# A change to a kernel

A Trainium2 kernel in raw Bass. Each change is traced through the code before it is run; then its result is given, and at the end why.

## The inputs

The reference program's inputs, by name, type and shape:

~~~text
L0_attn_hidden_states: float32 [1, 1024, 256]
L0_attn_Wq: float32 [256, 256]
L0_attn_Wk: float32 [256, 64]
L0_attn_Wv: float32 [256, 64]
L0_attn_Wo: float32 [256, 256]
L0_ffn_gate_w: float32 [60, 256]
L0_ffn_shared_gate_w: float32 [1, 256]
L0_ffn_w13: float32 [60, 352, 256]
L0_ffn_w2: float32 [60, 256, 176]
L0_ffn_se_gate_up_w: float32 [1408, 256]
L0_ffn_se_down_w: float32 [256, 704]
L0_c: float32 [1, 256]
L0_wmod: float32 [256, 1536]
~~~

## The kernel

This version passes the check below. Parts that the changes do not touch are left out, as marked.

~~~python
import concourse.bass as bass
from concourse import mybir
from contextlib import ExitStack
def adaln_layer(nc, x_in, cos_in, sin_in, c_in, wmod_in, wqkv_in, wo_in, wr_in, segu_in, sedn_in,
                w13_in, w2_in, xdisp, ychoice, out):
    f32, bf16, i32, u32 = mybir.dt.float32, mybir.dt.bfloat16, mybir.dt.int32, mybir.dt.uint32
    ALU, ACT, AX = mybir.AluOpType, mybir.ActivationFunctionType, mybir.AxisListType
    S, D = x_in.shape
    P = 128
    NT, NC = S // P, D // P
    HD, NH, NG = 16, 16, 4
    HP = 32
    Q_PARTS, K_PARTS = "hhhmml", "hmlhmh"
    SR = 6 * HD
    SM = SR + 2
    QKV = (NH + 2 * NG) * HD
    NE, TOPK = 60, 4
    I13 = w13_in.shape[2] // NC
    I = I13 // 2
    IC = I // 2
    ISH = segu_in.shape[1] // 2
    SHH = ISH // 2
    NSC = (ISH + P - 1) // P
    SLAST = ISH - (NSC - 1) * P
    MAXOV = (S * TOPK) // P - 1
    EPS = 1e-5
    RING = 10
    LAPS = NE // RING
    BUFS = 5
    U = 2 * NG
    LEAD = NT + 1
    STEPS = U * NT
    Q_FILL, O_FILL = [4 * LEAD + 2], []
    fills = 4 * LEAD + 2
    for n in range(STEPS):
        half = 2 * (n + LEAD < STEPS)
        fills += half
        if n % NT == 2 and n > NT:
            fills += 1
            O_FILL.append(fills)
        if n % NT == NT - 1 and n < STEPS - 1:
            fills += 2
            Q_FILL.append(fills)
        fills += half
    EARLY = NT - 1
    AT_BANK, WO_BANK, H2_BANK = (4, 5, 5, 7), (7, 4, 4, 5), (5, 7, 7, 4)
    NB = xdisp.shape[0] // P
    POOL_TILES = (2, 5)
    RW = D + 1
    N_EMPTY = BUFS + 1
    ctx = ExitStack()
    with ctx:
        def sb(name, shape, dt=f32):
            return ctx.enter_context(nc.sbuf_tensor(name, shape, dt))
        def ps(name, shape):
            return ctx.enter_context(nc.psum_tensor(name, shape, f32))
        def sem(name):
            return ctx.enter_context(nc.semaphore(name))
        x = sb("x", [P, NT, D])
        xh = sb("xh", [P, NT, RW])
        hT = sb("hT", [P, NC, S])
        qkv = sb("qkv", [P, NT, QKV])
        QS = sb("QS", [P, NT, NH, SR], bf16)
        QT = sb("QT", [P, NH, S], bf16)
        KT = sb("KT", [P, NG, S], bf16)
        MS = sb("MS", [P, 2, 4, 4, 2], bf16)
        negm = sb("negm", [P, 2, 4, 4])
        SC = sb("SC", [P, 2048])
        VA = sb("VA", [P, NT, NG, HP])
        QSf = QS[:, :, :, :].rearrange("p t h c -> p (t h c)").bitcast(f32)
        PT = [QSf[:, 2048 * b:2048 * b + 2048].rearrange("p (j q) -> p j q", j=4) for b in range(3)]
        OT = sb("OT", [P, 512])
        MOD = sb("MOD", [P, 6, D])
        modc = sb("modc", [P, 6, NC])
        wide = sb("wide", [P, NC * 6 * D])
        wqkv = sb("wqkv", [P, NC, QKV])
        wo = sb("wo", [P, NC, D])
        wr = sb("wr", [P, NC, NE + 1])
        segu = sb("segu", [P, NC, 2 * ISH])
        sedn = sb("sedn", [P, NSC, D])
        w13 = sb("w13", [P, RING, NC * I13])
        w2 = sb("w2", [IC, RING, 2 * D])
        ident = sb("ident", [P, P])
        identb = sb("identb", [P, P], bf16)
        ones = sb("ones", [P, P])
        upper = sb("upper", [P, P], bf16)
        onesb = sb("onesb", [P, P], bf16)
        cosr = sb("cosr", [P, NT, 4])
        sinr = sb("sinr", [P, NT, 4])
        ccol = sb("ccol", [P, 4, NC])
        stats = sb("stats", [P, NT, 6])
        mv = sb("mv", [P, NT, 2])
        veps = sb("veps", [P, NT])
        mhalf = sb("mhalf", [P, NT])
        rstd = sb("rstd", [P, NT])
        mx = sb("mx", [P, 2, 4, 4, 2])
        rsum = sb("rsum", [P, 2, 4, 4])
        iota_i = sb("iota_i", [P, NE], i32)
        iotaf = sb("iotaf", [P, NE])
        place_i = sb("place_i", [P, TOPK, NT], u32)
        spare_i = sb("spare_i", [P, BUFS], u32)
        zero = sb("zero", [P, 2], u32)
        yplace = sb("yplace", [P, BUFS], u32)
        top = sb("top", [P, NT, 8])
        topi = sb("topi", [P, NT, 8], u32)
        topf = sb("topf", [P, NT, 8])
        sgate = sb("sgate", [P, 2, NT])
        slotk = sb("slotk", [P, NT * TOPK])
        sloti = sb("sloti", [P, NT * TOPK], u32)
        novi = sb("novi", [1, 1], i32)
        ovei = sb("ovei", [1, MAXOV + 1], i32)
        KS = SC[:, :].bitcast(bf16)[:, 0:NT * NG * (SM + 2)].rearrange("p (t g c) -> p t g c", t=NT, g=NG)
        crep = SC[:, 1600:1600 + NC * P].rearrange("p (c n) -> p c n", c=NC)
        rt = xh[:, :, :].rearrange("p t n -> p (t n)")[:, 0:16 * (NH + NG) * 4].rearrange("p (k t n) -> p k t n", k=4, t=4)
        small = wqkv[:, :, :].rearrange("p c n -> p (c n)")
        empty = SC[:, 0:BUFS * RW].rearrange("p (b n) -> p b n", b=BUFS)
        grid = NT * NE
        probs = SC[:, 0:grid].rearrange("p (t e) -> p t e", t=NT)
        slot = SC[:, grid:2 * grid].rearrange("p (t e) -> p t e", t=NT)
        mask = SC[:, :].bitcast(bf16)[:, 4 * grid:5 * grid].rearrange("p (t e) -> p t e", t=NT)
        gt = SC[:, 3 * grid:3 * grid + NE * (NT - 1)].rearrange("p (e k) -> p e k", e=NE)
        gtmp = OT[:, 0:2 * D].rearrange("p (k n) -> p k n", k=2)
        wog = wide[:, 0:NC * D].rearrange("p (c n) -> p c n", c=NC)
        AT = qkv[:, :, :].rearrange("p t n -> p (t n)")[:, 0:NT * D].rearrange("p (t n) -> p t n", t=NT)
        QTf = QT[:, :, :].rearrange("p h s -> p (h s)").bitcast(f32)
        SH = QTf[:, 0:NT * D].rearrange("p (t n) -> p t n", t=NT)
        OH = QTf[:, 2048:2048 + NT * TOPK * NE].rearrange("p (t k e) -> p t k e", t=NT, k=TOPK)
        PR = QTf[:, 4096:4096 + NT * TOPK * NE].rearrange("p (t k e) -> p t k e", t=NT, k=TOPK)
        h2T = QTf[:, 6144:6144 + NC * S].rearrange("p (c s) -> p c s", c=NC)
        rows3 = lambda v: v.rearrange("p (t n) -> p t n", t=NT)
        XC = [xh, rows3(QSf[:, 0:NT * RW]), rows3(QSf[:, NT * RW:2 * NT * RW]),
              rows3(qkv[:, :, :].rearrange("p t n -> p (t n)")[:, 0:NT * RW])]
        at = [0]
        def carve(rows, width, n):
            at[0] += width * n
            return [QSf[0:rows, at[0] - width * (n - b):at[0] - width * (n - b) + width] for b in range(n)]
        XG, YS, XGT = carve(P, RW, BUFS), carve(P, D, BUFS), carve(P, D, 2)
        SL, HS, HST = carve(P, I, 2), carve(P, I, 2), carve(IC, 2 * P, 2)
        wmod = wide[:, :].rearrange("p (c n) -> p c n", c=NC)
        shg = wide[:, 0:ISH]
        shh = [wide[:, ISH * (1 + b):ISH * (2 + b)] for b in range(2)]
        shT = wide[:, 3 * ISH:3 * ISH + NSC * P].rearrange("p (c n) -> p c n", c=NSC)
        ringf = w13[:, :, :].rearrange("p r n -> p (r n)")
        KTf = KT[:, :, :].rearrange("p h s -> p (h s)").bitcast(f32)
        YG = [v[:, TOPK * D * b:TOPK * D * (b + 1)].rearrange("p (k n) -> p k n", k=TOPK)
              for v, b in [(ringf, b) for b in range(NT - 2)] + [(KTf, 0), (KTf, 1)]]
        EP = [ps(f"EP{p}", [P, 2, 512]) for p in range(2)]
        M2 = ps("M2", [P, 2, 512])
        PV = ps("PV", [P, 512])
        M3 = ps("M3", [P, 512])
        BANK = [EP[0][:, 0], EP[0][:, 1], EP[1][:, 0], EP[1][:, 1], M2[:, 0], M2[:, 1], PV[:, :], M3[:, :]]
        MR = [BANK[4], BANK[5], BANK[7]]
        ld_x, ld_c, ld_rope, ld_mod = [sem("ld_x0"), sem("ld_x1")], sem("ld_c"), sem("ld_rope"), [sem("ld_mod0"), sem("ld_mod1")]
        ld_qkv, ld_wo, ld_wr, ld_sh = sem("ld_qkv"), sem("ld_wo"), sem("ld_wr"), sem("ld_sh")
        ld_w = [sem(f"ld_w{r}") for r in range(RING // 2)]
        empty_st, empty_ok = sem("empty_st"), sem("empty_ok")
        s_place, s_placed, s_xc, m_place = sem("s_place"), sem("s_placed"), sem("s_xc"), sem("m_place")
        s_ident, s_const, s_iota, s_pad, s_rstd, s_va, s_ks = (sem(n) for n in ("s_ident", "s_const", "s_iota", "s_pad", "s_rstd", "s_va", "s_ks"))
        s_ec, s_crep, s_mod, s_modev, s_modc, s_mod1 = (sem(n) for n in ("s_ec", "s_crep", "s_mod", "s_modev", "s_modc", "s_mod1"))
        s_var, s_h, s_tr, s_trev = (sem(n) for n in ("s_var", "s_h", "s_tr", "s_trev"))
        s_qkv, s_qkvev, s_rope, s_split, s_qz, s_qs, s_qa = (sem(n) for n in ("s_qkv", "s_qkvev", "s_rope", "s_split", "s_qz", "s_qs", "s_qa"))
        s_qk, s_qkd, s_qkA, s_qkD = (sem(n) for n in ("s_qk", "s_qkd", "s_qkA", "s_qkD"))
        m_fill, m_free, a_free, s_negm = sem("m_fill"), sem("m_free"), sem("a_free"), sem("s_negm")
        e_fill, e_done, pv_step = sem("e_fill"), sem("e_done"), sem("pv_step")
        s_at, s_atev, s_wog, s_ao, s_x1 = (sem(n) for n in ("s_at", "s_atev", "s_wog", "s_ao", "s_x1"))
        s_var2, s_h2, s_tr2, s_tr2ev = (sem(n) for n in ("s_var2", "s_h2", "s_tr2", "s_tr2ev"))
        s_lg, s_ld, s_pe, s_mask, s_rank, s_cnt, s_slot, s_disp = (sem(n) for n in ("s_lg", "s_ld", "s_pe", "s_mask", "s_rank", "s_cnt", "s_slot", "s_disp"))
        s_gate, s_up, s_silu, s_shh, s_shtr, s_shT, s_dn, s_sh = (sem(n) for n in ("s_gate", "s_up", "s_silu", "s_shh", "s_shtr", "s_shT", "s_dn", "s_sh"))
        xg_ld, y_st = [sem(f"xg_ld{b}") for b in range(BUFS)], [sem(f"y_st{b}") for b in range(BUFS)]
        m_xt, m_xtev, m_gu, m_silu, m_h, m_ht, m_htev, m_y, m_yev = (sem(f"m_{n}") for n in ("xt", "xtev", "gu", "silu", "h", "ht", "htev", "y", "yev"))
        o_ld = sem("o_ld")
        s_yg = [sem(f"s_yg{t}") for t in range(NT)]
        s_acc, s_fin, out_st, dv, s_xm, s_base, s_finp, s_weighted, s_raw = sem("s_acc"), sem("s_fin"), sem("out_st"), sem("dv"), sem("s_xm"), sem("s_base"), sem("s_finp"), sem("s_weighted"), sem("s_raw")
        block = ctx.enter_context(nc.Block())
        def q_unit(n):
            return divmod(n, 2)
        QK = [(0, True, 0), (0, False, 0), (0, False, 2), (0, True, 2)] + [(0, False, j) for j in range(4, NH, 2)] + \
             [(1, False, 0), (1, False, 2), (1, True, 2)] + [(1, False, j) for j in range(4, NH, 2)]
        QK_FIRST, QK_H1 = 4, 10
        QK_DVE = (1, True, 0)
        tt0, tt1 = slice(0, NT // 2), slice(NT // 2, NT)
        q0, q1 = (qkv[:, tt, 0:NH * HD].rearrange("p t (h d) -> p t h d", d=HD) for tt in (tt0, tt1))
        def q0_part(c, i=None):
            o = HD * (Q_PARTS.index(c) if i is None else i)
            return QS[:, tt0, :, o:o + HD]
        def q1_part(c):
            return QS[:, tt1, :, HD * Q_PARTS.index(c):HD * Q_PARTS.index(c) + HD]
        def qk_evac(item, bank):
            h, is_k, j = item
            rows = SM if is_k else SR
            return ((KT if is_k else QT)[0:rows, j:j + 2, 512 * h:512 * h + 512],
                    bank[0:rows, :].bitcast(bf16).rearrange("p (j s) -> p j s", j=2))
        @block.sync
        def _(sp):
            wm = wmod_in.rearrange("(c p) n -> p c n", p=P)
            for h in range(2):
                sp.dma_start(x[:, 4 * h:4 * h + 4, :],
                             x_in[512 * h:512 * h + 512, :].rearrange("(t p) d -> p t d", p=P)).then_inc(ld_x[h], 16)
                if h == 0:
                    sp.dma_start(ccol[:, 0, :], c_in).then_inc(ld_c, 16)
                    sp.dma_start(wmod[:, :, 0:2 * D], wm[:, :, 0:2 * D]).then_inc(ld_mod[0], 16)
            sp.dma_start(wqkv[:, :, :], wqkv_in.rearrange("(c p) n -> p c n", p=P)).then_inc(ld_qkv, 16)
            sp.dma_start(cosr[:, :, :], cos_in).then_inc(ld_rope, 16)
            sp.dma_start(sinr[:, :, :], sin_in).then_inc(ld_rope, 16)
            sp.dma_start(wmod[:, :, 2 * D:6 * D], wm[:, :, 2 * D:6 * D]).then_inc(ld_mod[1], 16)
            sp.dma_start(wo[:, :, :], wo_in.rearrange("(c p) n -> p c n", p=P)).then_inc(ld_wo, 16)
            sp.dma_start(wr[:, :, :], wr_in.rearrange("(c p) n -> p c n", p=P)).then_inc(ld_wr, 16)
            sp.dma_start(segu[:, :, :], segu_in.rearrange("(c p) n -> p c n", p=P)).then_inc(ld_sh, 16)
            sp.dma_start(sedn[:, 0:NSC - 1, :],
                         sedn_in[0:(NSC - 1) * P, :].rearrange("(c p) n -> p c n", p=P)).then_inc(ld_sh, 16)
            sp.dma_start(sedn[0:SLAST, NSC - 1, :], sedn_in[(NSC - 1) * P:ISH, :]).then_inc(ld_sh, 16)
            def load_pair(e, k):
                sp.dma_start(w13[:, k:k + 2, :], w13_in[bass.ds(e, 2), :, :].rearrange("e p n -> p e n")).then_inc(ld_w[k // 2], 16)
                sp.dma_start(w2[:, k:k + 2, :], w2_in[bass.ds(e, 2), :, :].rearrange("e p n -> p e n")).then_inc(ld_w[k // 2], 16)
            for k in range(0, RING, 2):
                load_pair(k, k)
            sp.wait_ge(empty_ok, 2)
            full = NB - NB % BUFS
            for b in range(BUFS):
                sp.dma_start(xdisp[0:full * P, :].rearrange("(a b p) n -> b p a n", b=BUFS, p=P)[b],
                             empty[:, b, :].unsqueeze(1).to_broadcast([P, full // BUFS, RW])).then_inc(empty_st, 16)
            sp.dma_start(xdisp[full * P:, :].rearrange("(b p) n -> p b n", p=P), empty[:, 0:NB - full, :]).then_inc(empty_st, 16)
            def load_rows(e, b):
                sp.dma_start(XG[b], xdisp[bass.ds(e * P, P), :]).then_inc(xg_ld[b], 16)
            def expert(e, k, weights, rows):
                if weights and k % 2 == 0:
                    sp.wait_ge(m_y, e - 2)
                    load_pair(e + 6, (k + 6) % RING)
                if rows:
                    sp.wait_ge(m_xt, e + 1)
                    sp.wait_ge(m_place, e + 1)
                    load_rows(e + BUFS, k % BUFS)
            def overflow_weights(b, done):
                x = sp.value_load(ovei[0:1, bass.ds(b, 1)], min_val=0, max_val=NE - 1)
                sp.dma_start(w13[:, 0, :], w13_in[bass.ds(x, 1), :, :].rearrange("e p n -> p (e n)")).then_inc(done, 16)
                sp.dma_start(w2[:, 0, :], w2_in[bass.ds(x, 1), :, :].rearrange("e p n -> p (e n)")).then_inc(done, 16)
# ... lines 237 to 271 left out
        def _(pool):
# ... lines 273 to 312 left out
            for h in range(2):
# ... lines 314 to 316 left out
                pool.wait_ge(s_tr2, 2 * h + 2)
                pool.tensor_tensor(xh[:, tt, 0:D], xh[:, tt, 0:D], MOD[:, 4:5, :].to_broadcast([P, 4, D]), ALU.mult).then_inc(s_xm, 1)
                pool.wait_ge(s_xm, 2 * h + 1)
                pool.tensor_tensor(xh[:, tt, 0:D], xh[:, tt, 0:D], MOD[:, 3:4, :].to_broadcast([P, 4, D]), ALU.add).then_inc(s_xm, 1)
            pool.wait_ge(s_at, NT // 2)
            for k in range(TOPK):
# ... lines 323 to 328 left out
            for t in range(NT):
                if t == 2:
                    pool.wait_ge(s_slot, 2)
                for k in range(TOPK):
                    i = t * TOPK + k
                    pool.indirect_dma_start(out=xdisp, out_offset=bass.IndirectOffsetOnAxis(ap=sloti[:, i:i + 1], axis=0),
                                            in_=XC[k][:, t, :], in_offset=None).then_inc(s_disp, 16)
            pool.wait_ge(s_sh, EARLY)
            pool.tensor_tensor(x[:, 0:EARLY, :], x[:, 0:EARLY, :], SH[:, 0:EARLY, :], ALU.add).then_inc(s_base, 1)
            def send(e, b, ld, n, sent):
                pool.wait_ge(ld, n)
                if sent is not None:
                    pool.wait_ge(y_st[b], sent)
                pool.tensor_tensor(yplace[:, b:b + 1], XG[b][:, D:RW].bitcast(u32), zero[:, 0:1], ALU.add).then_inc(m_place, 1)
                pool.wait_ge(m_place, e + 1)
                pool.wait_ge(m_yev, e + 1)
                pool.tensor_tensor(zero[:, 1:2], zero[:, 0:1], zero[:, 0:1], ALU.add)
                pool.indirect_dma_start(out=ychoice, out_offset=bass.IndirectOffsetOnAxis(ap=yplace[:, b:b + 1], axis=0),
                                        in_=YS[b], in_offset=None).then_inc(y_st[b], 16)
            for e in range(BUFS):
                send(e, e, xg_ld[e], 16, None)
            with pool.Fori(1, NE // BUFS) as o:
                for b in range(BUFS):
# ... lines 352 to 358 left out
            for n, t in enumerate(POOL_TILES):
                pool.wait_ge(s_weighted, TOPK * (n + 1))
                for k in range(TOPK):
                    ins = pool.tensor_tensor(x[:, t, :], x[:, t, :], YG[t][:, k, :], ALU.add)
                    if k < TOPK - 1:
                        ins.then_inc(s_acc, 1)
# ... lines 365 to 367 left out
        def _(act):
            act.wait_ge(ld_c, 16)
            nc.scalar.activation(ccol[:, 1, :], ccol[:, 0, :], ACT.Exp, scale=-1.0).then_inc(s_ec, 1)
            def modulated(dst, bank, tp, k):
                for c in range(NC):
                    ins = nc.scalar.activation(dst[:, c, 256 * tp:256 * tp + 256].rearrange("p (t n) -> p t n", t=2),
                                               bank.rearrange("p (t c n) -> p t c n", t=2, c=NC)[:, :, c, :], ACT.Identity,
                                               scale=modc[:, k + 1, c:c + 1], bias=modc[:, k, c:c + 1])
                return ins
            act.wait_ge(s_modc, 1)
            def rows_T1(tp):
                act.wait_ge(s_tr, tp + 1)
                modulated(hT, BANK[3 + tp], tp, 0).then_inc(s_trev, 1)
# ... lines 381 to 400 left out
            for b in range(2):
                nc.scalar.activation(MOD[:, 2 + 2 * b:4 + 2 * b, :], BANK[4 + b].rearrange("p (b n) -> p b n", b=2), ACT.Copy).then_inc(s_modev, 1)
            nc.scalar.activation(modc[:, 3:5, :], BANK[3][:, 2 * NC:4 * NC].rearrange("p (k c) -> p k c", k=2), ACT.Copy).then_inc(s_modev, 1)
            for n, item in enumerate(QK):
                if n == QK_FIRST - 1:
# ... lines 406 to 418 left out
            def take_max(u):
                g, qh = q_unit(u)
                for i in range(2):
                    f = Q_FILL[u] - 1 + i
                    act.wait_ge(m_fill, f)
                    src = MR[(f - 1) % 3][SR:SM, :].bitcast(bf16).rearrange("p (j s) -> p j s", j=2)
                    nc.scalar.activation(QT[SR:SM, 4 * g + 2 * i:4 * g + 2 * i + 2, 512 * qh:512 * qh + 512], src, ACT.Copy).then_inc(a_free, 1)
            def attention_T(tp):
                act.wait_ge(s_at, tp + 1)
                for c in range(NC):
                    ins = nc.scalar.activation(hT[:, c, 256 * tp:256 * tp + 256].rearrange("p (t n) -> p t n", t=2),
                                               BANK[AT_BANK[tp]].rearrange("p (t c n) -> p t c n", t=2, c=NC)[:, :, c, :], ACT.Copy)
                ins.then_inc(s_trev, 1)
            def rows_T2(tp):
                act.wait_ge(s_tr2, tp + 1)
                modulated(h2T, BANK[H2_BANK[tp]], tp, 3).then_inc(s_tr2ev, 1)
            def row_copies(h):
                act.wait_ge(s_xm, 2 * h + 2)
                tt = slice(4 * h, 4 * h + 4)
                for k in range(1, TOPK):
                    ins = nc.scalar.activation(XC[k][:, tt, 0:D], xh[:, tt, 0:D], ACT.Copy)
                ins.then_inc(s_xc, 1)
            def router_exp(h):
                act.wait_ge(s_ld, h + 1)
                tt = slice(4 * h, 4 * h + 4)
                nc.scalar.activation(probs[:, tt, :], probs[:, tt, :], ACT.Exp).then_inc(s_pe, 1)
            take_max(0)
            for n in range(STEPS):
                for p in range(2):
                    if p == 1 and n % NT == 1 and n > NT:
                        u = n // NT - 1
                        act.wait_ge(pv_step, NT * (u + 1))
                        if u:
                            act.wait_ge(m_fill, O_FILL[u - 1])
                        nc.scalar.activation(OT[:, :], PV[:, :], ACT.Copy).then_inc(s_atev, 1)
                    if p == 1 and n % NT == NT - 1 and n < STEPS - 1:
                        take_max(n // NT + 1)
                    act.wait_ge(e_fill, 2 * n + p + 1)
                    if n >= 3 and p == 0:
                        act.wait_ge(pv_step, n - 2)
                    nc.scalar.activation(PT[n % 3][:, 2 * p:2 * p + 2, :], EP[p][:, :, :], ACT.Exp, scale=HD ** -0.5).then_inc(e_done, 1)
                if n == STEPS - 5:
                    attention_T(0)
                    attention_T(1)
            act.wait_ge(pv_step, STEPS)
            act.wait_ge(m_fill, O_FILL[U - 2])
            nc.scalar.activation(OT[:, :], PV[:, :], ACT.Copy).then_inc(s_atev, 1)
            act.wait_ge(s_mod1, 1)
            rows_T2(0)
            rows_T2(1)
# ... lines 469 to 478 left out
            def shared_evac(t):
                act.wait_ge(s_shtr, t + 1)
                if t:
                    act.wait_ge(s_dn, t)
                nc.scalar.activation(shT[:, 0:4, :], BANK[4].rearrange("p (c n) -> p c n", c=4), ACT.Copy)
                nc.scalar.activation(shT[:, 4, :], BANK[5][:, 0:P], ACT.Copy)
                nc.scalar.activation(shT[0:SLAST, 5, :], BANK[5][0:SLAST, P:2 * P], ACT.Copy).then_inc(s_shT, 1)
            def shared_silu(t):
                act.wait_ge(s_gate, t + 1)
                if t:
                    act.wait_ge(s_shh, t)
                nc.scalar.activation(shg.rearrange("p (a n) -> p a n", a=2), EP[0][:, :, 0:SHH], ACT.Silu).then_inc(s_silu, 1)
# ... lines 491 to 499 left out
            def silu(e, b, first=False):
                act.wait_ge(m_gu, e + 1)
                if not first:
                    act.wait_ge(m_h, e - 1)
                nc.scalar.activation(SL[b], BANK[b][:, 0:I], ACT.Silu).then_inc(m_silu, 1)
# ... lines 505 to 528 left out
        def _(dve):
            count = [0]
            def then(ins):
                count[0] += 1
                ins.then_inc(dv, 1)
                dve.wait_ge(dv, count[0])
            def statistics(h, var_sem):
                for t in range(4 * h, 4 * h + 4):
                    ins = nc.vector.bn_stats(stats[:, t, :], x[:, t, :])
                then(ins)
                for t in range(4 * h, 4 * h + 4):
                    ins = nc.vector.bn_aggr(mv[:, t, :], stats[:, t, :])
                then(ins)
                nc.vector.tensor_scalar(veps[:, 4 * h:4 * h + 4], mv[:, 4 * h:4 * h + 4, 1], EPS, None, ALU.add).then_inc(var_sem, 1)
            def normalise(h, done):
                for t in range(4 * h, 4 * h + 4):
                    ins = nc.vector.tensor_scalar(xh[:, t, 0:D], x[:, t, :], mv[:, t, 0:1], rstd[:, t:t + 1], ALU.subtract, ALU.mult)
                ins.then_inc(done, 1)
            dve.wait_ge(s_ec, 1)
            then(nc.vector.tensor_scalar(ccol[:, 2, :], ccol[:, 1, :], 1.0, None, ALU.add))
            then(nc.vector.reciprocal(ccol[:, 2, :], ccol[:, 2, :]))
            then(nc.vector.tensor_tensor(ccol[:, 3, :], ccol[:, 0, :], ccol[:, 2, :], ALU.mult))
            dve.wait_ge(s_const, 1)
            for c in range(NC):
                ins = nc.vector.tensor_scalar(crep[:, c, :], ones[:, :], ccol[:, 3, c:c + 1], None, ALU.mult)
            ins.then_inc(s_crep, 1)
            for h in range(2):
                dve.wait_ge(ld_x[h], 16)
                statistics(h, s_var)
            for h in range(2):
                dve.wait_ge(s_rstd, h + 1)
                normalise(h, s_h)
                if h == 0:
                    dve.wait_ge(s_mod, 1)
                    nc.vector.tensor_copy(modc[:, 0, :], BANK[0][:, 0:NC])
                    nc.vector.tensor_scalar(modc[:, 1, :], BANK[0][:, NC:2 * NC], 1.0, None, ALU.add).then_inc(s_modc, 1)
            dve.wait_ge(ld_rope, 32)
            dve.wait_ge(s_tr, NT // 2)
            for h in range(2):
                tt = slice(4 * h, 4 * h + 4)
                dve.wait_ge(s_qkvev, 4 * h + 4)
                pr = qkv[:, tt, 0:(NH + NG) * HD].rearrange("p t (h i two) -> p t h i two", h=NH + NG, two=2)
                a, b = pr[:, :, :, 0:4, 0], pr[:, :, :, 0:4, 1]
                cs = [w[:, tt, :].unsqueeze(2).to_broadcast([P, 4, NH + NG, 4]) for w in (cosr, sinr)]
                R = [rt[:, k].rearrange("p t (h i) -> p t h i", i=4) for k in range(4)]
                nc.vector.tensor_tensor(R[0], a, cs[0], ALU.mult)
                nc.vector.tensor_tensor(R[1], b, cs[1], ALU.mult)
                nc.vector.tensor_tensor(R[2], a, cs[1], ALU.mult)
                then(nc.vector.tensor_tensor(R[3], b, cs[0], ALU.mult))
                nc.vector.tensor_tensor(a, R[0], R[1], ALU.subtract)
                nc.vector.tensor_tensor(b, R[2], R[3], ALU.add).then_inc(s_rope, 1)
                dve.wait_ge(s_rope, h + 1)
                if h:
                    dve.wait_ge(s_qz, 3)
                    nc.vector.tensor_tensor(q0_part("l"), q0, q0_part("m"), ALU.subtract).then_inc(s_split, 1)
                kk = qkv[:, tt, NH * HD:(NH + NG) * HD].rearrange("p t (h d) -> p t h d", d=HD)
                part = lambda i: KS[:, tt, :, HD * i:HD * i + HD]
                first = {c: part(K_PARTS.index(c)) for c in "hml"}
                then(nc.vector.tensor_copy(first["h"], kk))
                then(nc.vector.tensor_tensor(kk, kk, first["h"], ALU.subtract))
                then(nc.vector.tensor_copy(first["m"], kk))
                then(nc.vector.tensor_tensor(first["l"], kk, first["m"], ALU.subtract))
                for i in range(3, 6):
                    ins = nc.vector.tensor_copy(part(i), first[K_PARTS[i]])
                ins.then_inc(s_ks, 1)
                if h == 0:
                    dve.wait_ge(s_qz, 1)
                    nc.vector.tensor_tensor(q0, q0, q0_part("h"), ALU.subtract).then_inc(s_qz, 1)
            dve.wait_ge(s_qkd, 1)
            dst, src = qk_evac(QK_DVE, BANK[6])
            nc.vector.tensor_copy(dst, src).then_inc(s_qkD, 1)
            ring, taken = [0], [0]
            def take():
                ring[0] += 1
                taken[0] += 1
                dve.wait_ge(m_fill, ring[0])
                return MR[(ring[0] - 1) % 3]
            def row_max(k, heads):
                u, s = divmod(k, NT)
                for j in heads:
                    src = take()
                    nc.vector.reduce_max(mx[:, u % 2, s // 2, j, s % 2:s % 2 + 1], src, AX.X).then_inc(m_free, 1)
            def minus_max(u):
                dve.wait_ge(m_free, taken[0])
                m, part = negm[:, u % 2], MS[:, u % 2]
                then(nc.vector.tensor_reduce(out=m, in_=mx[:, u % 2], axis=AX.X, op=ALU.max, negate=True))
                then(nc.vector.tensor_copy(part[:, :, :, 0], m))
                nc.vector.tensor_tensor(part[:, :, :, 1], m, part[:, :, :, 0], ALU.subtract).then_inc(s_negm, 1)
            def take_output(u):
                g, qh = q_unit(u)
                bank = take()
                if u == U - 1:
                    bank = BANK[4]
                o = bank.rearrange("p (t j c) -> p t j c", t=4, j=4)
                then(nc.vector.reciprocal(rsum[:, u % 2], o[:, :, :, HD]))
                nc.vector.tensor_tensor(AT[:, 4 * qh:4 * qh + 4, 4 * HD * g:4 * HD * (g + 1)].rearrange("p t (j d) -> p t j d", j=4),
                                        o[:, :, :, 0:HD], rsum[:, u % 2].unsqueeze(3).to_broadcast([P, 4, 4, HD]), ALU.mult).then_inc(m_free, 1)
            for k in range(LEAD):
                row_max(k, (2, 3, 0, 1))
                if k % NT == NT - 1:
                    minus_max(k // NT)
            ring[0] += 2
            dve.wait_ge(s_modev, 3)
            nc.vector.tensor_scalar(MOD[:, 4, :], MOD[:, 4, :], 1.0, None, ALU.add)
            nc.vector.tensor_scalar(modc[:, 4, :], modc[:, 4, :], 1.0, None, ALU.add).then_inc(s_mod1, 1)
            for k in (2, 5):
                g0 = gtmp[:, 0, :]
                g1 = gtmp[:, 1, :]
                nc.vector.tensor_scalar(g0, MOD[:, k, :], 0.0, 2.0, ALU.is_ge, ALU.mult)
                then(nc.vector.scalar_tensor_tensor(out=g1, in0=MOD[:, k, :], scalar=-1.0, in1=MOD[:, k, :], op0=ALU.mult, op1=ALU.max))
                then(nc.vector.tensor_scalar(g1, g1, 0.25, None, ALU.max))
                then(nc.vector.scalar_tensor_tensor(out=MOD[:, k, :], in0=g0, scalar=-1.0, in1=g1, op0=ALU.add, op1=ALU.mult))
            dve.wait_ge(ld_wo, 16)
            nc.vector.tensor_tensor(wog[:, :, :], wo[:, :, :], MOD[:, 2:3, :].to_broadcast([P, NC, D]), ALU.mult).then_inc(s_wog, 1)
            for n in range(STEPS):
                k = n + LEAD
                if k < STEPS:
                    row_max(k, (2, 3))
                if n % NT == 2 and n > NT:
                    take_output(n // NT - 1)
                if n % NT == NT - 1 and n < STEPS - 1:
                    ring[0] += 2
                if k < STEPS:
                    row_max(k, (0, 1))
                    if k % NT == NT - 1:
                        minus_max(k // NT)
            def second_norm(h):
                for tp in (2 * h, 2 * h + 1):
                    dve.wait_ge(s_ao, tp + 1)
                    nc.vector.tensor_tensor(x[:, 2 * tp:2 * tp + 2, :], x[:, 2 * tp:2 * tp + 2, :],
                                            BANK[WO_BANK[tp]].rearrange("p (t n) -> p t n", t=2), ALU.add).then_inc(s_x1, 1)
                dve.wait_ge(s_x1, 2 * h + 2)
                statistics(h, s_var2)
                dve.wait_ge(s_rstd, h + 3)
                normalise(h, s_h2)
            def shared_mul(t):
                dve.wait_ge(s_silu, t + 1)
                dve.wait_ge(s_up, t + 1)
                if t >= 2:
                    dve.wait_ge(s_shtr, t - 1)
                nc.vector.tensor_tensor(shh[t % 2].rearrange("p (a n) -> p a n", a=2), shg.rearrange("p (a n) -> p a n", a=2),
                                        EP[1][:, :, 0:SHH], ALU.mult).then_inc(s_shh, 1)
            def shared_out(t):
                dve.wait_ge(s_dn, t + 1)
                nc.vector.scalar_tensor_tensor(out=SH[:, t, :], in0=BANK[6 + t % 2][:, 0:D], scalar=sgate[:, 0, t:t + 1],
                                               in1=MOD[:, 5, :], op0=ALU.mult, op1=ALU.mult).then_inc(s_sh, 1)
            lg = BANK[6][:, 0:NT * (NE + 1)].rearrange("p (t e) -> p t e", t=NT)
            sm = small
            mxl, sml = sm[:, 0:NT], sm[:, NT:2 * NT]
            def router(h):
                tt = slice(4 * h, 4 * h + 4)
                wide4 = lambda v: v[:, tt].unsqueeze(2).to_broadcast([P, 4, NE])
                dve.wait_ge(s_lg, h + 1)
                then(nc.vector.reduce_max(mxl[:, tt], lg[:, tt, 0:NE], AX.X))
                nc.vector.tensor_copy(sgate[:, 1, tt], lg[:, tt, NE])
                nc.vector.tensor_tensor(probs[:, tt, :], lg[:, tt, 0:NE], wide4(mxl), ALU.subtract).then_inc(s_ld, 1)
                dve.wait_ge(s_pe, 2 * h + 1)
                then(nc.vector.reduce_sum(sml[:, tt], probs[:, tt, :], AX.X))
                then(nc.vector.reciprocal(sml[:, tt], sml[:, tt]))
                then(nc.vector.tensor_tensor(probs[:, tt, :], probs[:, tt, :], wide4(sml), ALU.mult))
                if h:
                    shared_mul(0)
                for t in range(4 * h, 4 * h + 4):
                    ins = nc.vector.max(top[:, t, :], probs[:, t, :])
                then(ins)
                for t in range(4 * h, 4 * h + 4):
                    ins = nc.vector.max_index(topi[:, t, :], top[:, t, :], probs[:, t, :])
                then(ins)
                then(nc.vector.tensor_copy(topf[:, tt, :], topi[:, tt, :]))
                for t in range(4 * h, 4 * h + 4):
                    ins = nc.vector.tensor_tensor(OH[:, t], iotaf[:, :].unsqueeze(1).to_broadcast([P, TOPK, NE]),
                                                  topf[:, t, 0:TOPK].unsqueeze(2).to_broadcast([P, TOPK, NE]), ALU.is_equal)
                then(ins)
                nc.vector.tensor_reduce(out=mask[:, tt, :], in_=OH[:, tt].rearrange("p t k e -> p t e k"), axis=AX.X, op=ALU.max).then_inc(s_mask, 1)
            dve.wait_ge(empty_st, 16 * N_EMPTY)
            dve.wait_ge(s_iota, 2)
            second_norm(0)
            take_output(U - 1)
            router(0)
            second_norm(1)
            router(1)
            then(nc.vector.tensor_scalar(sgate[:, 1, :], sgate[:, 0, :], 1.0, None, ALU.add))
            then(nc.vector.reciprocal(sgate[:, 0, :], sgate[:, 1, :]))
            shared_mul(1)
            cnt, nov, inc, off, base = (sm[:, 64 * (k + 1):64 * (k + 1) + NE] for k in range(5))
            thr = sm[:, 400:400 + NT - 1]
            nc.vector.tensor_scalar(thr, iotaf[:, 1:NT], float(P), None, ALU.mult)
            then(nc.vector.tensor_scalar(base, iotaf[:, :], float(P), None, ALU.mult))
            dve.wait_ge(s_rank, 1)
            rank = BANK[7][:, 0:NT * NE].rearrange("p (t e) -> p t e", t=NT)
            nc.vector.tensor_copy(cnt, BANK[6][:, 0:NE]).then_inc(s_cnt, 1)
            dve.wait_ge(s_cnt, 1)
            then(nc.vector.tensor_tensor(gt, cnt.unsqueeze(2).to_broadcast([P, NE, NT - 1]),
                                         thr.unsqueeze(1).to_broadcast([P, NE, NT - 1]), ALU.is_gt))
            then(nc.vector.reduce_sum(nov, gt, AX.X))
            then(nc.vector.tensor_tensor_scan(inc, ones[:, 0:NE], nov, 0.0, ALU.mult, ALU.add))
            then(nc.vector.tensor_tensor(off, inc, nov, ALU.subtract))
            then(nc.vector.tensor_scalar(off, off, float(P), float(P * (NE - 1)), ALU.mult, ALU.add))
            then(nc.vector.tensor_tensor(off, off, base, ALU.subtract))
            nc.vector.scalar_tensor_tensor(out=slot[:, :, :], in0=rank, scalar=float(P), in1=off.unsqueeze(1).to_broadcast([P, NT, NE]),
                                           op0=ALU.is_ge, op1=ALU.mult)
            then(nc.vector.tensor_tensor(probs[:, :, :], rank, base.unsqueeze(1).to_broadcast([P, NT, NE]), ALU.add))
            then(nc.vector.tensor_tensor(slot[:, :, :], slot[:, :, :], probs[:, :, :], ALU.add))
            for a, b in ((0, 2), (2, NT)):
                k = slice(TOPK * a, TOPK * b)
                then(nc.vector.tensor_tensor(PR[:, a:b], OH[:, a:b], slot[:, a:b, :].unsqueeze(2).to_broadcast([P, b - a, TOPK, NE]), ALU.mult))
                then(nc.vector.reduce_sum(slotk[:, k], PR[:, a:b].rearrange("p t k e -> p (t k) e"), AX.X))
                nc.vector.tensor_copy(sloti[:, k], slotk[:, k]).then_inc(s_slot, 1)
                if a == 0:
                    shared_mul(2)
                    shared_out(0)
            nc.vector.tensor_scalar(novi[0:1, 0:1], inc[0:1, NE - 1:NE], 1.0, None, ALU.max)
            ove = PR.rearrange("p t k e -> p (t k) e")[0:1, 0:MAXOV]
            then(nc.vector.tensor_tensor(ove, inc[0:1, :].unsqueeze(1).to_broadcast([1, MAXOV, NE]),
                                         iotaf[0:1, 0:MAXOV].unsqueeze(2).to_broadcast([1, MAXOV, NE]), ALU.is_le))
            then(nc.vector.reduce_sum(slotk[0:1, 0:MAXOV], ove, AX.X))
            nc.vector.tensor_scalar(ovei[0:1, 0:MAXOV], slotk[0:1, 0:MAXOV], float(NE - 1), None, ALU.min).then_inc(s_slot, 1)
            shared_out(1)
            for t in range(3, EARLY):
                shared_mul(t)
                shared_out(t - 1)
            def hidden_T(e1, b):
                dve.wait_ge(m_ht, e1)
                nc.vector.tensor_copy(HST[b], BANK[4 + b][0:IC, 0:2 * P]).then_inc(m_htev, 1)
            def rows_T(e1, b):
                dve.wait_ge(m_xt, e1)
                nc.vector.tensor_copy(XGT[b], BANK[2 + b][:, 0:D]).then_inc(m_xtev, 1)
            def hidden(e1, b):
                dve.wait_ge(m_silu, e1)
                nc.vector.tensor_tensor(HS[b], SL[b], BANK[b][:, I:2 * I], ALU.mult).then_inc(m_h, 1)
            def result(e, k, sent):
                dve.wait_ge(m_y, e + 1)
                if sent is not None:
                    dve.wait_ge(y_st[k % BUFS], sent)
                nc.vector.tensor_tensor(YS[k % BUFS], BANK[6 + k % 2][:, 0:D], MOD[:, 5, :], ALU.mult).then_inc(m_yev, 1)
            def expert(e, k, prev, nxt):
                if prev:
                    hidden_T(e, 1 - k % 2)
                if nxt:
                    rows_T(e + 2, 1 - k % 2)
                hidden(e + 1, k % 2)
# ... lines 770 to 772 left out
            for k in range(RING):
                expert(k, k, prev=k > 0, nxt=k > 0)
                if k >= 2:
                    result(k - 2, k - 2, 16 * ((k - 2) // BUFS) if k - 2 >= BUFS else None)
            with dve.Fori(1, LAPS - 1) as o:
                for k in range(RING):
# ... lines 779 to 794 left out
            def combine(tiles):
                for t in tiles:
                    dve.wait_ge(s_yg[t], 16)
                for k in range(TOPK):
                    for t in tiles:
                        ins = nc.vector.scalar_tensor_tensor(out=x[:, t, :], in0=YG[t][:, k, :], scalar=top[:, t, k:k + 1],
                                                             in1=x[:, t, :], op0=ALU.mult, op1=ALU.add)
                        if k == TOPK - 1:
                            ins.then_inc(s_fin, 1)
                    if k < TOPK - 1:
                        then(ins)
# ... lines 806 to 809 left out
            for t in range(EARLY, NT):
                shared_out(t)
                dve.wait_ge(s_sh, t + 1)
                then(nc.vector.tensor_tensor(x[:, t, :], x[:, t, :], SH[:, t, :], ALU.add))
            combine((3, 4))
            combine((6,))
            combine((7,))
        @block.tensor
        def _(pe):
            mm, tr = nc.tensor.matmul, nc.tensor.transpose
            I_ = ident[:, :]
            def transpose_tiles(src, bank, tp):
                for t in range(2):
                    for c in range(NC):
                        o = (t * NC + c) * P
                        ins = tr(bank[:, o:o + P], src[:, 2 * tp + t, c * P:(c + 1) * P], I_)
                return ins
            def mod_columns(k, bank):
                for m in range(2):
                    for d in range(NC):
                        for c in range(NC):
                            o = (k + m) * D + d * P
                            at = (2 * (k > 0) + m) * NC + d
                            ins = mm(bank[:, at:at + 1], wmod[:, c, o:o + P], ccol[:, 3, c:c + 1], start=c == 0, stop=c == NC - 1)
                return ins
# ... lines 835 to 838 left out
            def rows_T1(tp):
                pe.wait_ge(s_h, tp // 2 + 1)
                transpose_tiles(xh, BANK[3 + tp], tp).then_inc(s_tr, 1)
            rows_T1(0)
            rows_T1(1)
            pe.wait_ge(ld_qkv, 16)
            pe.wait_ge(s_modc, 1)
            for t in range(NT):
                if t == 2:
                    rows_T1(2)
                    rows_T1(3)
                pe.wait_ge(s_trev, max(t // 2 + 1, t - 3))
                for c in range(NC):
                    ins = mm(BANK[(7 + t) % 8][:, 0:QKV], hT[:, c, t * P:(t + 1) * P], wqkv[:, c, :], start=c == 0, stop=c == NC - 1)
# ... lines 853 to 859 left out
            def transpose_qk(item, bank, done):
                h, is_k, j = item
                b = bank.bitcast(bf16)
                for i in range(2):
                    for t in range(4):
                        src = (KS[:, 4 * h + t, j + i, 0:SM] if is_k else QS[:, 4 * h + t, j + i, :])
                        o = (4 * i + t) * P
                        ins = tr(b[0:SM if is_k else SR, o:o + P], src, identb[:, :])
                ins.then_inc(done, 1)
            def transpose_later(n):
                if n == QK_H1:
                    pe.wait_ge(s_qa, 2)
                pe.wait_ge(s_qkA, n - 3)
                transpose_qk(QK[n], BANK[n % 4], s_qk)
# ... lines 874 to 876 left out
            for n in range(QK_FIRST):
# ... lines 878 to 880 left out
                if n == 3:
                    pe.wait_ge(s_modev, 3)
                transpose_qk(QK[n], BANK[n], s_qk)
            pe.wait_ge(s_ks, 2)
# ... lines 885 to 888 left out
            def fill(taker):
                n = len(took)
                took.append(taker)
                if n >= 3:
                    pe.wait_ge(took[n - 3], took[:n - 2].count(took[n - 3]))
                return MR[n % 3]
            def scores_for_max(k, heads):
                u, s = divmod(k, NT)
                g, qh = q_unit(u)
                q0 = (4 * qh + s // 2) * P
                for j in heads:
                    mm(fill(m_free), QT[0:SR, 4 * g + j, q0:q0 + P], KT[0:SR, g, 512 * (s % 2):512 * (s % 2) + 512], start=True, stop=True).then_inc(m_fill, 1)
            def transpose_max(u):
                pe.wait_ge(s_negm, u + 1)
                for i in range(2):
                    b = fill(a_free).bitcast(bf16)
                    for j in range(2):
                        for t in range(4):
                            o = (4 * j + t) * P
                            ins = tr(b[SR:SM, o:o + P], MS[:, u % 2, t, 2 * i + j, :], identb[:, :])
                    ins.then_inc(m_fill, 1)
            def transpose_output(u):
                pe.wait_ge(s_atev, u + 1)
                b = fill(m_free)
                if u == U - 1:
                    b = BANK[4]
                for t in range(4):
                    ins = tr(b[:, t * P:(t + 1) * P], OT[:, t * P:(t + 1) * P], I_)
                ins.then_inc(m_fill, 1)
            def scores(n, p):
                u, tt = divmod(n, NT)
                g, qh = q_unit(u)
                if n:
                    pe.wait_ge(e_done, 2 * (n - 1) + p + 1)
                for i in range(2):
                    j = 2 * p + i
                    ins = mm(EP[p][:, i, :], KT[0:SM, g, tt * P:(tt + 1) * P], QT[0:SM, 4 * g + j, 512 * qh:512 * qh + 512], start=True, stop=True)
                ins.then_inc(e_fill, 1)
            def output(n):
                u, tt = divmod(n, NT)
                g, qh = q_unit(u)
                pe.wait_ge(e_done, 2 * n + 2)
                if tt == 0 and u:
                    pe.wait_ge(s_atev, u)
                for j in range(4):
                    ins = mm(PV[HP * j:HP * j + HP, :], VA[:, tt, g, :], PT[n % 3][:, j, :], start=tt == 0, stop=tt == NT - 1)
                ins.then_inc(pv_step, 1)
            def attention_T(tp):
                transpose_tiles(AT, BANK[AT_BANK[tp]], tp).then_inc(s_at, 1)
            def project(tp):
                pe.wait_ge(s_wog, 1)
                pe.wait_ge(s_trev, NT // 2 + tp + 1)
                for t in range(2):
                    for c in range(NC):
                        ins = mm(BANK[WO_BANK[tp]][:, t * D:(t + 1) * D], hT[:, c, (2 * tp + t) * P:(2 * tp + t + 1) * P],
                                 wog[:, c, :], start=c == 0, stop=c == NC - 1)
                ins.then_inc(s_ao, 1)
            def rows_T2(tp):
                pe.wait_ge(s_h2, tp // 2 + 1)
                transpose_tiles(xh, BANK[H2_BANK[tp]], tp).then_inc(s_tr2, 1)
            LATER = {0: (4, 5), 1: (6, 7), 2: (8, 9), 4: (10, 11), 5: (12, 13), 6: (14, 15), 7: (16, 17), 8: (18,)}
            for k in range(LEAD):
# ... lines 951 to 957 left out
            pe.wait_ge(s_va, 2)
            for n in range(STEPS):
                k = n + LEAD
                u = n // NT
                if n % NT == 0:
                    pe.wait_ge(a_free, 2 * u + 2)
                scores(n, 0)
                if k < STEPS:
                    scores_for_max(k, (2, 3))
                if n % NT == 2 and n > NT:
                    transpose_output(u - 1)
                if n % NT == NT - 1 and n < STEPS - 1:
                    transpose_max(u + 1)
                scores(n, 1)
                if k < STEPS:
                    scores_for_max(k, (0, 1))
                if n:
                    output(n - 1)
                if n == STEPS - 5:
                    pe.wait_ge(m_free, took.count(m_free))
                    attention_T(0)
                    attention_T(1)
                if n in (STEPS - 4, STEPS - 3):
                    project(n - STEPS + 4)
            rows_T2(0)
            rows_T2(1)
            output(STEPS - 1)
            transpose_output(U - 1)
            def logits(tiles):
                for t in tiles:
                    pe.wait_ge(s_tr2ev, t // 2 + 1)
                    for c in range(NC):
                        ins = mm(BANK[6][:, t * (NE + 1):(t + 1) * (NE + 1)], h2T[:, c, t * P:(t + 1) * P], wr[:, c, :],
                                 start=c == 0, stop=c == NC - 1)
                return ins
            def shared_half(t, part, a):
                for c in range(NC):
                    o = part * ISH + a * SHH
                    ins = mm(EP[part][:, a, 0:SHH], h2T[:, c, t * P:(t + 1) * P], segu[:, c, o:o + SHH], start=c == 0, stop=c == NC - 1)
                return ins
            def shared_in(t, part, done):
                if t:
                    pe.wait_ge(s_shh if part else s_silu, t)
                shared_half(t, part, 0)
                shared_half(t, part, 1).then_inc(done, 1)
# ... lines 1003 to 1019 left out
            def ranks():
                pe.wait_ge(s_mask, 2)
                for t in range(NT):
                    for s in range(t):
                        mm(BANK[7][:, t * NE:(t + 1) * NE], onesb[:, :], mask[:, s, :], start=s == 0, stop=False)
                    mm(BANK[7][:, t * NE:(t + 1) * NE], upper[:, :], mask[:, t, :], start=t == 0, stop=True)
                for t in range(NT):
                    ins = mm(BANK[6][:, 0:NE], onesb[:, :], mask[:, t, :], start=t == 0, stop=t == NT - 1)
                ins.then_inc(s_rank, 1)
            def shared_T(t):
                pe.wait_ge(s_shh, t + 1)
                if t:
                    pe.wait_ge(s_shT, t)
                for c in range(NSC):
                    w = P if c < NSC - 1 else SLAST
                    ins = tr(BANK[4 + c // 4][0:w, (c % 4) * P:(c % 4 + 1) * P], shh[t % 2][:, c * P:c * P + w], I_)
                ins.then_inc(s_shtr, 1)
            def shared_down(t):
                pe.wait_ge(s_shT, t + 1)
                if t >= 2:
                    pe.wait_ge(s_sh, t - 1)
                else:
                    pe.wait_ge((s_cnt, s_slot)[t], 1)
                for c in range(NSC):
                    w = P if c < NSC - 1 else SLAST
                    ins = mm(BANK[6 + t % 2][:, 0:D], shT[0:w, c, :], sedn[0:w, c, :], start=c == 0, stop=c == NSC - 1)
                ins.then_inc(s_dn, 1)
# ... lines 1047 to 1060 left out
            def rows(b, q, ld, n):
                pe.wait_ge(ld, n)
                for c in range(NC):
                    ins = tr(BANK[2 + b][:, c * P:(c + 1) * P], XG[q][:, c * P:(c + 1) * P], I_)
                ins.then_inc(m_xt, 1)
            def gate_up(e1, b, r):
                pe.wait_ge(m_xtev, e1)
                for c in range(NC):
                    ins = mm(BANK[b][:, 0:I13], XGT[b][:, c * P:(c + 1) * P], w13[:, r, c * I13:(c + 1) * I13], start=c == 0, stop=c == NC - 1)
                ins.then_inc(m_gu, 1)
            def hidden_T(e1, b):
                pe.wait_ge(m_h, e1)
                for c in range(2):
                    ins = tr(BANK[4 + b][0:IC, c * P:(c + 1) * P], HS[b][:, c * IC:(c + 1) * IC], I_)
                ins.then_inc(m_ht, 1)
            def down(e1, b, r):
                pe.wait_ge(m_htev, e1)
                for c in range(2):
                    ins = mm(BANK[6 + b][:, 0:D], HST[b][:, c * P:(c + 1) * P], w2[:, r, c * D:(c + 1) * D], start=c == 0, stop=c == 1)
                ins.then_inc(m_y, 1)
            def expert(e, k, loads, nxt, first=False):
# ... lines 1082 to 1085 left out
                if not (first and k == 0):
                    hidden_T(e, 1 - b)
                if nxt is not None:
                    q = (k + 1) % BUFS
                    rows(1 - b, q, xg_ld[q], nxt)
# ... lines 1091 to 1099 left out
            for k in range(RING):
                expert(k, k, 32, 16 * ((k + 1) // BUFS + 1) if k else None, first=True)
            with pe.Fori(1, LAPS - 1) as o:
                for k in range(RING):
                    expert(o * RING + k, k, o * 32 + 32, o * (16 * RING // BUFS) + 16 * ((k + 1) // BUFS + 1))
            for e in range(NE - RING, NE + 1):
                expert(e, e % RING, 32 * (e // RING + 1), 16 * ((e + 1) // BUFS + 1) if e < NE else None)
            hidden_T(NE + 1, 0)
            pe.wait_ge(m_yev, NE - 2)
# ... lines 1109 to 1130 left out
def kernel(**inputs):
# ... lines 1132 to 1135 left out
    S, D = a["attn_hidden_states"].shape[1:]
    P, NC = 128, D // 128
    E, I2, _ = a["ffn_w13"].shape
    I = I2 // 2
    half = 8
    inv = (np.float32(1.0) / np.float32(10000.0) ** (np.arange(0, half, 2, dtype=np.float32) / np.float32(half))).astype(np.float32)
    ang = np.arange(S, dtype=np.float32)[:, None] * inv[None, :]
    table = lambda f: np.ascontiguousarray(f(ang).astype(np.float32).reshape(S // P, P, half // 2).transpose(1, 0, 2))
    arrays = {
# ... lines 1145 to 1148 left out
        "wqkv": np.concatenate([a["attn_Wq"], a["attn_Wk"], a["attn_Wv"]], axis=1),
        "wo": a["attn_Wo"],
        "wr": np.concatenate([a["ffn_gate_w"], a["ffn_shared_gate_w"]], axis=0).T,
        "segu": a["ffn_se_gate_up_w"].T,
# ... lines 1153 to 1159 left out
    args = [nc.dram_tensor("in_" + k, v.shape, f32, kind="ExternalInput").ap() for k, v in arrays.items()]
    rows = (E + S * 4 // P - 1) * P
    tables = [nc.dram_tensor(k, shape, f32, kind="Internal").ap() for k, shape in
              (("xdisp", (rows, D + 1)), ("ychoice", (S * 4 + 5 * P, D)))]
    o = nc.dram_tensor("out", (S, D), f32, kind="ExternalOutput").ap()
# ... lines 1165 to 1168 left out
~~~

## The check

Each version is built for the chip and then run in the instruction-level simulator with its race detector on. The run must end, and the outputs must be finite and agree with the reference within bounds. A version can fail by a data race, a semaphore race, a deadlock, NaN or inf, wrong values, a read of memory that it has not written, or a refusal by the build. The simulator fills memory that was never written with NaN and refuses most reads of bytes that still belong to an earlier tile.

## Change 1, to the kernel above

~~~diff
--- before.py
+++ after.py
@@ -119,7 +119,7 @@
         slot = SC[:, grid:2 * grid].rearrange("p (t e) -> p t e", t=NT)
         mask = SC[:, :].bitcast(bf16)[:, 4 * grid:5 * grid].rearrange("p (t e) -> p t e", t=NT)
         gt = SC[:, 3 * grid:3 * grid + NE * (NT - 1)].rearrange("p (e k) -> p e k", e=NE)
-        gtmp = OT[:, 0:2 * D].rearrange("p (k n) -> p k n", k=2)
+        gtmp = xh[:, :, :].rearrange("p t n -> p (t n)")[:, 0:2 * D].rearrange("p (k n) -> p k n", k=2)
         wog = wide[:, 0:NC * D].rearrange("p (c n) -> p c n", c=NC)
         AT = qkv[:, :, :].rearrange("p t n -> p (t n)")[:, 0:NT * D].rearrange("p (t n) -> p t n", t=NT)
         QTf = QT[:, :, :].rearrange("p h s -> p (h s)").bitcast(f32)
@@ -628,20 +628,21 @@
                 if k % NT == NT - 1:
                     minus_max(k // NT)
             ring[0] += 2
-            dve.wait_ge(s_modev, 3)
-            nc.vector.tensor_scalar(MOD[:, 4, :], MOD[:, 4, :], 1.0, None, ALU.add)
-            nc.vector.tensor_scalar(modc[:, 4, :], modc[:, 4, :], 1.0, None, ALU.add).then_inc(s_mod1, 1)
-            for k in (2, 5):
-                g0 = gtmp[:, 0, :]
-                g1 = gtmp[:, 1, :]
-                nc.vector.tensor_scalar(g0, MOD[:, k, :], 0.0, 2.0, ALU.is_ge, ALU.mult)
-                then(nc.vector.scalar_tensor_tensor(out=g1, in0=MOD[:, k, :], scalar=-1.0, in1=MOD[:, k, :], op0=ALU.mult, op1=ALU.max))
-                then(nc.vector.tensor_scalar(g1, g1, 0.25, None, ALU.max))
-                then(nc.vector.scalar_tensor_tensor(out=MOD[:, k, :], in0=g0, scalar=-1.0, in1=g1, op0=ALU.add, op1=ALU.mult))
-            dve.wait_ge(ld_wo, 16)
-            nc.vector.tensor_tensor(wog[:, :, :], wo[:, :, :], MOD[:, 2:3, :].to_broadcast([P, NC, D]), ALU.mult).then_inc(s_wog, 1)
             for n in range(STEPS):
                 k = n + LEAD
+                if k == STEPS:
+                    dve.wait_ge(s_modev, 3)
+                    nc.vector.tensor_scalar(MOD[:, 4, :], MOD[:, 4, :], 1.0, None, ALU.add)
+                    nc.vector.tensor_scalar(modc[:, 4, :], modc[:, 4, :], 1.0, None, ALU.add).then_inc(s_mod1, 1)
+                    for k in (2, 5):
+                        g0 = gtmp[:, 0, :]
+                        g1 = gtmp[:, 1, :]
+                        nc.vector.tensor_scalar(g0, MOD[:, k, :], 0.0, 2.0, ALU.is_ge, ALU.mult)
+                        then(nc.vector.scalar_tensor_tensor(out=g1, in0=MOD[:, k, :], scalar=-1.0, in1=MOD[:, k, :], op0=ALU.mult, op1=ALU.max))
+                        then(nc.vector.tensor_scalar(g1, g1, 0.25, None, ALU.max))
+                        then(nc.vector.scalar_tensor_tensor(out=MOD[:, k, :], in0=g0, scalar=-1.0, in1=g1, op0=ALU.add, op1=ALU.mult))
+                    dve.wait_ge(ld_wo, 16)
+                    nc.vector.tensor_tensor(wog[:, :, :], wo[:, :, :], MOD[:, 2:3, :].to_broadcast([P, NC, D]), ALU.mult).then_inc(s_wog, 1)
                 if k < STEPS:
                     row_max(k, (2, 3))
                 if n % NT == 2 and n > NT:
~~~

### Trace

**Step 1. The diff, hunk by hunk.**
- Hunk 1 moves `gtmp`, a `[P, 2, D]` f32 scratch, from `OT[:, 0:2*D]` to the first `2*D` floats of `xh`.
- Hunk 2a removes, ahead of the vector step loop, the waits on `s_modev` and `ld_wo`, the +1 updates of `MOD[:, 4]` and `modc[:, 4]` (`s_mod1`), the gate computation on `MOD` rows 2 and 5, and the `wog` product (`s_wog`).
- Hunk 2b puts the same lines inside `for n in range(STEPS)`, under `if k == STEPS:`, before `row_max(k, (2, 3))`. It touches `MOD`, `modc`, `xh`, `wog` (in `wide`), `dv`, `s_mod1`, `s_wog` and the Python name `k`.

**Step 2. Sizes.** The two 512-row halves give S = 1024 and NT = 8. The view `p (t c n)` with t = 2, n = 128 on a 512-float bank gives NC = 2, D = 256, RW = 257. U = 8, LEAD = 9, STEPS = 64. `k == STEPS` holds once, at n = 55.

**Step 3. Is the new `gtmp` free at n = 55?** It covers flat floats 0 to 511 of `xh`: row 0 with its column 256, and row 1 up to column 254. `rt` occupies flat floats 0 to 1279 and is vector scratch; the vector engine waited `s_tr` >= 4 before writing it, so the first transposes of `xh` are done. The next printed vector writer is `normalise` in `second_norm`, later on that same queue. The Pool accesses to `xh` printed wait `s_tr2`, which needs `s_h2` from that later `normalise`. The loop in lines 323 to 328, partly left out, follows `pool.wait_ge(s_at, NT // 2)`; in intended order that count comes after the last `take_output`. `OT` would not have been free here, since ACT writes it during the loop. The relocation closes.

**Step 4. Do the consumers tolerate a later `s_mod1` and `s_wog`?** ACT waits `s_mod1` only after its whole step loop. PE waits `s_wog` in `project`, first at n = 60. The vector engine reaches n = 55 after `row_max(63, …)` and `minus_max(7)`, both done at n = 54, so PE's `transpose_max(7)` has its `s_negm` of 8. `wide` is not used by a printed line in between, and `s_modev` >= 3 still precedes the write of `wog`. The `then` helper still orders g0, g1 and the update of `MOD`. No cycle comes from the lateness itself.

**Step 5. What does `k` hold after the moved block?** The block contains `for k in (2, 5):`. In its old place the following loop assigned `k = n + LEAD` afresh. In its new place `k` is already 64 for this step, and the inner loop overwrites it. When it ends, k = 5. The next line is `if k < STEPS:` followed by `row_max(k, (2, 3))`. Does 5 < 64 fire? Yes. So at n = 55 the vector program is built with `row_max(5, (2, 3))` and further down `row_max(5, (0, 1))`, four takes that the intended step does not have. `5 % NT` is 5, so no extra `minus_max`.

**Step 6. Does PE supply these takes?** PE has its own loop and its own `k`, which is 64 at n = 55, so both calls of `scores_for_max` are skipped. Count the fills F issued before n = 55:
- the initial part is `4 * LEAD + 2` = 38;
- 55 steps of four give 220;
- outputs at n = 10, 18, 26, 34, 42, 50 give 6;
- `transpose_max` at n = 7, 15, 23, 31, 39, 47 gives 12.

F = 276. After that PE makes two at n = 55 (`transpose_max(7)`), one at n = 58 (`transpose_output(6)`) and one after the loop (`transpose_output(7)`): 280 altogether. This agrees with `Q_FILL`, whose last value is 278.

**Step 7. Run the vector engine at n = 55.** It enters with `ring[0]` = 276.
- `row_max(5, (2, 3))`: `take` waits `m_fill` >= 277, then 278. Both are met by `transpose_max(7)`. It reduces `MR[0]` (bank 4) and `MR[1]` (bank 5), which belong to ACT's `take_max(7)`, and adds two extra `m_free`.
- The skip `ring[0] += 2` makes 280.
- `row_max(5, (0, 1))`: `take` waits `m_fill` >= 281.

PE never makes more than 280 fills in this protocol. The wait cannot be met.

**Step 8. Could a later increment of `m_fill` rescue it?** The printed increments are in `scores_for_max`, `transpose_max` and `transpose_output`. PE proceeds: at n = 58 `transpose_output(6)` brings 279. At n = 59 `pe.wait_ge(m_free, took.count(m_free))` is one beyond the true count before the output is taken; the extra `m_free` increments satisfy it falsely. `project` finds `s_wog` set, since the block ran before the stuck take. Then `rows_T2(0)` waits `s_h2` >= 1, which the vector engine gives only in `second_norm(0)`, after the loop. PE stops there with `m_fill` at 279; ACT stops at `pv_step` >= 64, as `output(63)` follows `rows_T2` on PE. The vector engine stays at 281. Lines 951 to 957 are left out, but they belong to the lead part, whose total of 38 is fixed by the printed `Q_FILL`.

**Step 9. Does a race come earlier?** The spurious reads of banks 4 and 5 come after the fills that wrote them. ACT reads partitions 96 and 97 of the same banks about then, a read against a read. The Trainium skill's PSUM page says two engines reading one bank and quadrant at once also collide on the chip; whether the detector counts it is not shown. Another candidate is PE's `attention_T(1)` into bank 5 at n = 59: its `m_free` threshold is reached by the spurious read of bank 4 alone, leaving the bank 5 read formally uncovered. In time that read is four steps earlier, and the semaphore will already hold both increments. The bytes of `mx[:, 0, 2, …]` are overwritten, but unit 6's maxima, the last held there, are already consumed. These are possible reports, not certain ones.

**Step 10. Operands.** The moved instructions keep engine and shapes; `xh` is SBUF f32, as `OT` was. Nothing there invites a build refusal.

**Step 11. Forecast.** The moved addresses and waits hold up, but the inner loop variable clobbers `k`, adding four takes at n = 55, the third of which waits for fill 281 of at most 280. That stall occurs on every schedule; the bank conflict of step 9 is the lesser possibility. The run is expected to end in a deadlock.

Verdict before the run: it deadlocks (chance of passing: 3 in 100).

### Result

The version failed with a data race.

~~~text
PsumBankConflict: PSUM bank conflict (core 0): DVE READ(M2) and the earlier Activation READ(M2) both use PSUM bank 4, partitions 96-127, and nothing orders them: the earlier instruction is Activation instruction #181 and engine DVE is only synchronized with Activation instructions through #178.
Prior Instruction I-1192 : ACT Activation wait:S[m_fill]>=277 out=[dt.bfloat16@QT_set+1585664:[[16384, 2], [1024, 2], [1, 512]]] in=[dt.bfloat16@M2_set+196608:[[2048, 2], [1, 1024]], 0, 1, 0] func=ActivationFunctionType.Copy  update:S[a_free]++1
Current Instruction I-2206 : DVE TensorReduce wait:S[m_fill]>=277 out=[dt.float32@mx_set+21:[[64, 128], [1, 1]]] in=[dt.float32@M2_set:[[1024, 128], [1, 512]]] op=AluOpType.max axis=AxisListType.X  update:S[m_free]++1
~~~

## Trying a fix

Step 5 found it: `for k in (2, 5):` leaves `k` at 5. The DVE read waiting for `m_fill` 277 and writing `mx` offset 21 (s = 5, j = 2) is that spurious `row_max`; it meets `take_max(7)`'s ACT read of bank 4, as step 9 suspected. The loop needs its own name.

~~~diff
--- before.py
+++ after.py
@@ -635,11 +635,11 @@
                     nc.vector.tensor_scalar(MOD[:, 4, :], MOD[:, 4, :], 1.0, None, ALU.add)
                     nc.vector.tensor_scalar(modc[:, 4, :], modc[:, 4, :], 1.0, None, ALU.add).then_inc(s_mod1, 1)
-                    for k in (2, 5):
+                    for row in (2, 5):
                         g0 = gtmp[:, 0, :]
                         g1 = gtmp[:, 1, :]
-                        nc.vector.tensor_scalar(g0, MOD[:, k, :], 0.0, 2.0, ALU.is_ge, ALU.mult)
-                        then(nc.vector.scalar_tensor_tensor(out=g1, in0=MOD[:, k, :], scalar=-1.0, in1=MOD[:, k, :], op0=ALU.mult, op1=ALU.max))
+                        nc.vector.tensor_scalar(g0, MOD[:, row, :], 0.0, 2.0, ALU.is_ge, ALU.mult)
+                        then(nc.vector.scalar_tensor_tensor(out=g1, in0=MOD[:, row, :], scalar=-1.0, in1=MOD[:, row, :], op0=ALU.mult, op1=ALU.max))
                         then(nc.vector.tensor_scalar(g1, g1, 0.25, None, ALU.max))
-                        then(nc.vector.scalar_tensor_tensor(out=MOD[:, k, :], in0=g0, scalar=-1.0, in1=g1, op0=ALU.add, op1=ALU.mult))
+                        then(nc.vector.scalar_tensor_tensor(out=MOD[:, row, :], in0=g0, scalar=-1.0, in1=g1, op0=ALU.add, op1=ALU.mult))
                     dve.wait_ge(ld_wo, 16)
                     nc.vector.tensor_tensor(wog[:, :, :], wo[:, :, :], MOD[:, 2:3, :].to_broadcast([P, NC, D]), ALU.mult).then_inc(s_wog, 1)
~~~

With `row` as the inner name, `k` stays 64 at n = 55, both `row_max` calls are skipped, and `ring[0]` goes from 276 to 278, so the last two takes wait for fills 279 and 280, which PE makes. The moved block still precedes PE's wait on `s_wog` at n = 60 and ACT's on `s_mod1`. The remaining risk is the scratch in `xh`, should a left-out line touch those bytes unordered; the printed users are ordered, so a pass is likely. Chance of passing: 92 in 100.

The patched version passed the check.

The pass confirms that the block can sit at `n` = 55 with its scratch in `xh`, once its loop has its own name. The patched version was not run on a chip. The patch cures the fault: the stray `row_max` calls are no longer emitted, so the program itself changes, with no wait added and no part of the change given up. The code shows no second place to mend. The four renamed lines are one edit in effect.

## Why change 1 failed

The deciding rule is the message's, and the Trainium skill's PSUM page states it too: two engines on one bank and quadrant must be ordered, reads included. Before the change the inner loop stood ahead of `for n in range(STEPS)`, where `k = n + LEAD` reassigned the name. A chip would be harmed: overlapping reads raise `PSUM_COLLISION` and mostly return wrong data, and by the code's arithmetic the later wait for fill 281 of 280 would hang (not run).

The trace in hindsight. Step 11 went wrong, on ground laid in step 9. Step 9 cited the read-against-read rule, but left it with "whether the detector counts it is not shown", and step 11 called it "the lesser possibility". The check as printed lists a data race without naming bank conflicts; the result shows that the detector reports two unordered reads of one bank and quadrant. In the code both readers are released by the same fill, with no wait between them. The stall at 281 comes two takes later, so the conflict is met first.

Step 8 saw the `m_free` wait at `n` = 59 falsely satisfied, but missed one consequence: the vector engine is stuck before `take_output(6)`, so `attention_T(0)` and `attention_T(1)` would read the last head group's `AT` columns before they are written (not run). The patched version has neither this, the stall nor the bank 5 exposure, because all came from the stray calls.

To carry over. When a block is moved into an unrolled Python loop, check whether its own loop variables overwrite names the enclosing iteration still reads. If this yields a stray PSUM read, look for another engine that uses that bank and quadrant with nothing ordering the two, such as one released by the same semaphore value, before ranking a later stall first.
